# Filler matmuls on zeros inside the expert-affinity stage of the tensor engine

A Trainium2 kernel in raw Bass, reviewed for correctness before it was run.

## The reference

~~~python
import numpy as np
import jax
import jax.numpy as jnp
def _softmax(x, axis=-1):
    return jax.nn.softmax(x, axis=axis)
def _gelu(x):
    return jax.nn.gelu(x, approximate=True)
def _silu(x):
    return jax.nn.silu(x)
def _sigmoid(x):
    return jax.nn.sigmoid(x)
def _layernorm(x, axis=-1, eps=1e-05):
    m = jnp.mean(x, axis=axis, keepdims=True)
    v = jnp.var(x, axis=axis, keepdims=True)
    return (x - m) / jnp.sqrt(v + eps)
def _scatter_add(tgt, idx, src, axis=0):
    return tgt.at[idx].add(src)
def _segment_sum(src, seg, n):
    return jax.ops.segment_sum(src, seg, n)
kernel_name = 'mk_prb_d1_jaxref_r8_dc11f1'
def setup_inputs(seed: int=0):
    np.random.seed(seed)
    _w = jnp.asarray
    def _L0_attn_setup():
        import jax, jax.numpy as jnp
        import numpy as np
        D_MODEL = 128
        SCALE = float(np.sqrt(D_MODEL))
        key = jax.random.key(seed)
        k1, k2, k3 = jax.random.split(key, 3)
        input_data = jax.random.normal(k1, (4, 256, D_MODEL), dtype=jnp.float32)
        qk = jax.random.normal(k2, (D_MODEL, D_MODEL), dtype=jnp.float32) / SCALE
        ov = jax.random.normal(k3, (D_MODEL, D_MODEL), dtype=jnp.float32) / SCALE
        return {'input_data': input_data, 'qk': qk, 'ov': ov}
    _L0_attn_in = _L0_attn_setup()
    def _L0_ffn_setup():
        import jax, jax.numpy as jnp
        import numpy as np
        B, S, D, F, E = (8, 128, 128, 512, 8)
        EPS = 1e-05
        key = jax.random.key(seed)
        ks = jax.random.split(key, 4)
        s = 0.02
        return {'input_features': jax.random.normal(ks[0], (B, S, D), jnp.float32), 'centroids': jax.random.normal(ks[1], (E, D), jnp.float32) * 0.1, 'ln_g': jnp.ones((E, D), jnp.float32), 'ln_b': jnp.zeros((E, D), jnp.float32), 'w1': jax.random.normal(ks[2], (E, D, F), jnp.float32) * s, 'b1': jnp.zeros((E, F), jnp.float32), 'w2': jax.random.normal(ks[3], (E, F, D), jnp.float32) * s, 'b2': jnp.zeros((E, D), jnp.float32)}
    _L0_ffn_in = _L0_ffn_setup()
    _d = {'L0_attn_input_data': _L0_attn_in['input_data'], 'L0_attn_qk': _L0_attn_in['qk'], 'L0_attn_ov': _L0_attn_in['ov'], 'L0_ffn_centroids': _L0_ffn_in['centroids'], 'L0_ffn_ln_g': _L0_ffn_in['ln_g'], 'L0_ffn_ln_b': _L0_ffn_in['ln_b'], 'L0_ffn_w1': _L0_ffn_in['w1'], 'L0_ffn_b1': _L0_ffn_in['b1'], 'L0_ffn_w2': _L0_ffn_in['w2'], 'L0_ffn_b2': _L0_ffn_in['b2']}
    _x0 = _d['L0_attn_input_data']
    _d['L0_attn_input_data'] = jax.random.normal(jax.random.fold_in(jax.random.key(seed), 1), (2, 2048, 128), dtype=_x0.dtype)
    del _x0
    return _d
def reference(L0_attn_input_data, L0_attn_qk, L0_attn_ov, L0_ffn_centroids, L0_ffn_ln_g, L0_ffn_ln_b, L0_ffn_w1, L0_ffn_b1, L0_ffn_w2, L0_ffn_b2):
    def _L0_attn_ref(input_data, qk, ov):
        import jax, jax.numpy as jnp
        import numpy as np
        D_MODEL = 128
        SCALE = float(np.sqrt(D_MODEL))
        S = input_data.shape[1]
        scores = jnp.einsum('bsd,de,bte->bst', input_data, qk, input_data) / SCALE
        causal = jnp.tril(jnp.ones((S, S), dtype=bool))
        scores = jnp.where(causal, scores, -jnp.inf)
        attn = jax.nn.softmax(scores, axis=-1)
        return jnp.einsum('bst,btd,de->bse', attn, input_data, ov)
    def _L0_ffn_ref(input_features, centroids, ln_g, ln_b, w1, b1, w2, b2):
        import jax, jax.numpy as jnp
        import numpy as np
        B, S, D, F, E = (8, 128, 128, 512, 8)
        EPS = 1e-05
        x = input_features.reshape(-1, D)
        aff = jax.lax.stop_gradient(x @ centroids.T)
        eid = jnp.argmax(aff, axis=-1)
        alpha = jax.nn.sigmoid(jnp.sum(x * centroids[eid], axis=-1, keepdims=True))
        mu = jnp.mean(x, axis=-1, keepdims=True)
        var = jnp.mean((x - mu) ** 2, axis=-1, keepdims=True)
        xn = (x - mu) * jax.lax.rsqrt(var + EPS)
        xln = xn * ln_g[eid] + ln_b[eid]
        onehot = jax.nn.one_hot(eid, E, dtype=x.dtype)
        ffn = jnp.zeros_like(x)
        for e in range(E):
            h = jax.nn.relu(xln @ w1[e] + b1[e])
            ffn = ffn + onehot[:, e:e + 1] * (h @ w2[e] + b2[e])
        out = x + alpha * ffn
        return out.reshape(input_features.shape)
    x = L0_attn_input_data
    xn = _layernorm(x, axis=-1)
    x = x + _L0_attn_ref(xn, L0_attn_qk, L0_attn_ov) + _L0_ffn_ref(xn, L0_ffn_centroids, L0_ffn_ln_g, L0_ffn_ln_b, L0_ffn_w1, L0_ffn_b1, L0_ffn_w2, L0_ffn_b2)
    return x
_drawn_inputs = setup_inputs
def setup_inputs(seed=0):
    import zlib
    import numpy as np
    out = dict(_drawn_inputs(seed))
    spreads = {'L0_ffn_ln_g': (1.0, 0.6),
     'L0_ffn_ln_b': (0.0, 2.0),
     'L0_ffn_b1': (0.0, 0.635),
     'L0_ffn_b2': (0.0, 0.1)}
    factors = {}
    for name, (base, spread) in spreads.items():
        noise = np.random.default_rng([zlib.crc32(name.encode()), seed]).standard_normal(out[name].shape)
        drawn = base * np.exp(spread * noise) if base else spread * noise
        out[name] = jnp.asarray(drawn.astype(out[name].dtype))
    for name, factor in factors.items():
        out[name] = (out[name] * factor).astype(out[name].dtype)
    return out
~~~

## The kernel before

This version passed the check below.

Parts that the change does not touch are left out, as marked.

~~~python
import concourse.bass as bass
from concourse import mybir
from contextlib import ExitStack
F32 = mybir.dt.float32
F16 = mybir.dt.float16
BF16 = mybir.dt.bfloat16
I32 = mybir.dt.int32
U8 = mybir.dt.uint8
U32 = mybir.dt.uint32
ALU = mybir.AluOpType
ACT = mybir.ActivationFunctionType
AX = mybir.AxisListType
P = 128
EPS = 1e-5
W_SCALE = 16.0
QK_SCALE = 64.0
SHIFT = 32.0
MASK = -1e30
def flat(ap):
    return ap.rearrange("p a b -> p (a b)")
GT = 4
BG = 4
STEP0 = [0, 4, 12, 24]
STEPS = 40
def step_of(n):
    b, k = divmod(n, STEPS)
    g = max(i for i in range(BG) if STEP0[i] <= k)
    return b, g, k - STEP0[g]
def entries(text):
    return [(word.split(".")[0],) + tuple(int(k) for k in word.split(".")[1:]) for word in text.split()]
ORDER = entries("""
VAR.0.1 VAR.1.2 LE.0.1 MISC WU C0 C1 C2 T.0 W1.0 W1.1 BIASa RN.0.1 RN.1.2 RN.2.3 BASE.0 RN.3.4 BASE.1 BASE.2 Vl.0 T.1
C0a C1a LE.1.2 C2a AE.0 Ta.0 AE.1 AE.2 AE.3 AE.4 W1h.0 W1h.1 Ta.1 LE.2.3 Vf.0 Qa.0 Qa.1 W1l.0 AE.5 LE.3.4 Va.0 Vf.1
W1l.1 ROW.0.1 C1v C2v BIAS Tl.0 ROW.1.2 VAR.2.3 Tl.1 VAR.3.4 RN.4.8 BASE.3 W2l.0 W2l.1 BASE.4 BASE.5 BASE.6 COL0
BASE.7 W2l.2 W2l.3 W2l.4 S.0 S.1 S.2 S.3 S.4 S.5 S.6 S.7 Ql.0 Ql.1 VAR.4.8 V.0 W1b.0 W1b.1 Q.0 Q.1 V.1 M.0.0.0.0
MR.0.0.0.0 M.0.0.1.0 MR.0.0.1.0 W1.2 W1.3 M.0.0.3.0 MR.0.0.3.0 W1b.2 W1b.3 M.0.0.2.0 MR.0.0.2.0 RM.0.0 T.2 M.0.1.1.0
MR.0.1.1.0 Tl.2 W1.4 M.0.1.3.1 MR.0.1.3.1 M.0.1.0.1 MR.0.1.0.1 M.0.1.1.1 MR.0.1.1.1 XA.2 W1h.2 W1h.3 W1l.2 LE.4.8 Ta.2
W1l.3 W1l.4 M.0.1.2.1 MR.0.1.2.1 Q.2 M.0.1.3.0 MR.0.1.3.0 Ql.2 M.0.1.2.0 MR.0.1.2.0 W1.5 ROW.4.8 SH.0.0 W1h.4 XA.3
Qa.2 XA.5 SHa.0.0 W2.0 W2.1 W2.2 EX.0 W1h.5 EX.1 EX.2 XA.7 SHa.0.1 EX.3 W2.3 W2.4 R2a M.0.1.0.0 MR.0.1.0.0 RM.0.1
M.0.2.3.1 MR.0.2.3.1 X.0 M.0.2.1.1 MR.0.2.1.1 M.0.2.2.0 MR.0.2.2.0 X.1 X.2 M.0.2.1.0 MR.0.2.1.0 M.0.2.2.1 MR.0.2.2.1
W1l.5 X.3 M.0.2.3.2 MR.0.2.3.2 SH.0.1 R2 Ta.3 Ta.4 Ta.5 EX.4 EX.5 Ta.6 Ta.7 Qa.3 P.0 M.0.2.0.1 M.0.2.1.2 MR.0.2.0.1
P.1 MR.0.2.1.2 M.0.2.0.0 MR.0.2.0.0 X.4 X.5 M.0.2.0.2 MR.0.2.0.2 M.0.2.3.0 MR.0.2.3.0 R2n T.3 T.4 T.5 X.6 P.2 T.6 T.7
Tl.3 Tl.4 Tl.5 QT.0.0.0 Tl.6 Tl.7 Q.3 X.7 Ql.3 M.0.2.2.2 MR.0.2.2.2 RM.0.2 X.8 P.3 M.0.3.1.0 MR.0.3.1.0 M.0.3.3.1
MR.0.3.3.1 M.0.3.2.0 MR.0.3.2.0 QT.0.0.1 AFF.0 M.0.3.1.1 MR.0.3.1.1 AFF.1 CH.0 CH.1 P.4 P.5 P.6 M.0.3.0.3 MR.0.3.0.3
V.2 X.9 X.10 M.0.3.3.2 MR.0.3.3.2 P.7 X.11 CNT SIG SH.0.2 M.0.3.3.3 PL Sl.0 MR.0.3.3.3 QT.0.1.0 QT.0.1.1 P.8 X.12 P.9
P.10 P.11 M.0.3.0.1 MR.0.3.0.1 M.0.3.1.3 MR.0.3.1.3 X.13 X.14 X.15 X.16 X.17 P.12 M.0.3.2.2 MR.0.3.2.2 Sl.1 P.13 P.14
M.0.3.2.3 MR.0.3.2.3 M.0.3.0.2 MR.0.3.0.2 M.0.3.1.2 MR.0.3.1.2 P.15 M.0.3.3.0 MR.0.3.3.0 X.18 M.0.3.0.0 MR.0.3.0.0
P.16 M.0.3.2.1 Sl.2 MR.0.3.2.1 V.3 V.4 V.5 X.19 V.6 V.7 X.20 P.17 Q.4 P.18 P.19 W2.5 W2.6 PICK EX.6 EX.7 EX.8 EX.9
Vf.2 SGa Va.1 Sh.0 Va.2 SHa.0.2 EX.10 EX.11 EX.12 EX.13 EX.14 Sh.1 Sh.2 Sh.3 Sh.4 Sh.5 EX.15 EX.16 EX.17 Va.3 Va.4
Va.5 Va.6 Va.7 EX.18 EX.19 EX.20 Qa.4 Sh.6 Sh.7 EX.21 EX.22 EX.23 SHa.0.3 EH.24 EX.24 Qa.5 Qa.6 EH.25 EX.25 EH.26
EX.26 EH.27 EX.27 EH.28 EX.28 EH.29 EX.29 SHa.1.0 AE.6 EH.30 EX.30 EH.31 AE.7 EX.31 EH.32 EX.32 EH.33 EX.33 EH.34
EX.34 EH.35 EX.35 EH.36 EX.36 EH.37 EX.37 EH.38 EH.39 EX.38 EX.39 SHa.1.1 EH.40 EX.40 EH.41 EX.41 EH.42 EX.42 W1h.6
EH.43 EX.43 EH.44 EX.44 EH.45 EX.45 EH.46 Qa.7 EX.46 Vl.1 Vl.2 Vl.3 Vl.4 Vl.5 RM.0.3 Vl.6 Sl.3 Sl.4 BLK Sl.5 Vl.7
M.1.0.3.0 X.21 MR.1.0.3.0 Ql.4 X.22 REG X.23 SH.0.3 P.20 P.21 P.22 M.1.0.1.0 MR.1.0.1.0 P.23 M.1.0.0.0 MR.1.0.0.0 X.24
QT.0.2.0 QT.0.2.1 M.1.0.2.0 MR.1.0.2.0 XL.24 Ql.5 Ql.6 SC.0 SC.1 SC.2 SC.3 SC.4 SC.5 SC.6 SC.7 SC.8 SC.9 SC.10 SC.11
SC.12 SC.13 SC.14 SC.15 SC.16 SC.17 SC.18 SC.19 SC.20 SC.21 SC.22 SC.23 SC.24 SC.25 SC.26 SC.27 SC.28 SC.29 SC.30
SC.31 W2l.5 W2l.6 W2l.7 Q.5 Q.6 X.25 X.26 M.1.1.2.0 RM.1.0 XL.25 MR.1.1.2.0 X.27 X.28 M.1.1.1.0 M.1.1.0.1 MR.1.1.1.0
MR.1.1.0.1 P.24 PB.24 P.25 M.1.1.3.1 MR.1.1.3.1 X.29 M.1.1.1.1 PB.25 XL.26 XL.27 MR.1.1.1.1 M.1.1.3.0 MR.1.1.3.0 XL.28
Sl.6 P.26 PB.26 SH.1.0 P.27 PB.27 M.1.1.2.1 X.30 M.1.1.0.0 MR.1.1.0.0 XL.29 MR.1.1.2.1 XL.30 P.28 P.29 M.1.2.2.1
RM.1.1 MR.1.2.2.1 X.31 PB.28 PB.29 X.32 X.33 P.30 PB.30 M.1.2.0.2 X.34 M.1.2.3.1 P.31 P.32 PB.31 PB.32 XL.31 Sl.7
XL.32 XL.33 XL.34 MR.1.2.3.1 MR.1.2.0.2 M.1.2.1.0 X.35 P.33 PB.33 P.34 PB.34 XL.35 XL.36 XL.37 MR.1.2.1.0 X.36 X.37
M.1.2.3.0 MR.1.2.3.0 P.35 P.36 X.38 X.39 SH.1.1 PB.35 PB.36 XL.38 XL.39 P.37 M.1.2.1.2 MR.1.2.1.2 P.38 P.39 PB.37
M.1.2.2.0 X.40 MR.1.2.2.0 M.1.2.2.2 M.1.2.0.1 X.41 X.42 QT.0.3.0 MR.1.2.2.2 QT.0.3.1 PB.38 PB.39 X.43 W1.6 P.40 P.41
PB.40 PB.41 X.44 X.45 X.46 P.42 P.43 PB.42 PB.43 Q.7 M.1.2.0.0 M.1.2.1.1 X.47 XL.40 XL.41 MR.1.2.0.1 XL.42 XL.43 W1l.6
QT.1.0.0 QT.1.0.1 MR.1.2.0.0 XL.44 XL.45 Ql.7 XL.46 XL.47 P.44 P.45 PB.44 X.48 PB.45 P.46 P.47 M.1.2.3.2 MR.1.2.3.2
MR.1.2.1.1 RM.1.2 XL.48 XL.49 XL.50 PB.46 X.49 X.50 PB.47 W1.7 X.51 P.48 P.49 PB.48 M.1.3.1.3 M.1.3.0.1 EH.47 EX.47
EH.48 EX.48 EH.49 EH.50 EX.49 EX.50 W1h.7 EH.51 EX.51 W2.7 RE.0 RE.1 RE.2 YS.0 RE.3 RE.4 RE.5 YS.1 RE.6 RE.7 YS.2 RE.8
RE.9 YS.3 RE.10 RE.11 RE.12 YS.4 YS.5 RE.13 RE.14 RE.15 YS.6 RE.16 RE.17 YS.7 RE.18 RE.19 YS.8 RE.20 RE.21 RE.22 RE.23
YS.9 YS.10 RE.24 RE.25 RE.26 YS.11 RE.27 RE.28 RE.29 YS.12 YS.13 RE.30 YS.14 SHa.1.2 RE.31 RE.32 RE.33 RE.34 YS.15
RE.35 RE.36 RE.37 YS.16 RE.38 YS.17 W1l.7 XL.51 QT.1.1.0 QT.1.1.1 PB.49 P.50 P.51 PB.50 M.1.3.3.0 PB.51 HI.0 HI.1 HI.2
OUT.0 OUT.1 HI.3 OUT.2 HI.4 HI.5 LO.0 LO.1 LO.2 MR.1.3.0.1 LO.3 MR.1.3.3.0 MR.1.3.1.3 LO.4 LO.5 LO.6 LO.7 LO.8 LO.9
LO.10 OUT.3 HI.6 M.1.3.1.0 OUT.4 HI.7 OUT.5 HI.8 M.1.3.0.3 OUT.6 M.1.3.0.2 HI.9 OUT.7 HI.10 OUT.8 HI.11 OUT.9 HI.12
OUT.10 OUT.11 HI.13 MR.1.3.1.0 LO.11 MR.1.3.0.3 LO.12 LO.13 LO.14 LO.15 LO.16 LO.17 MR.1.3.0.2 OUT.12 HI.14 HI.15
OUT.13 M.1.3.3.3 HI.16 M.1.3.0.0 OUT.14 HI.17 OUT.15 OUT.16 HI.18 HI.19 LO.18 LO.19 LO.20 LO.21 MR.1.3.0.0 LO.22
MR.1.3.3.3 LO.23 LO.24 LO.25 LO.26 LO.27 LO.28 LO.29 LO.30 OUT.17 HI.20 OUT.18 OUT.19 HI.21 OUT.20 HI.22 HI.23
M.1.3.3.2 MR.1.3.3.2 OUT.21 HI.24 OUT.22 HI.25 OUT.23 HI.26 OUT.24 HI.27 OUT.25 SH.1.2 HI.28 OUT.26 HI.29 M.1.3.2.2
OUT.27 HI.30 OUT.28 OUT.29 HI.31 HI.32 OUT.30 HI.33 LO.31 LO.32 LO.33 M.1.3.2.0 MR.1.3.2.0 OUT.31 HI.34 LO.34
M.1.3.1.2 MR.1.3.1.2 MR.1.3.2.2 LO.35 LO.36 LO.37 OUT.32 HI.35 OUT.33 OUT.34 HI.36 HI.37 LO.38 M.1.3.2.1 MR.1.3.2.1
M.1.3.3.1 MR.1.3.3.1 OUT.35 HI.38 X.52 M.1.3.1.1 OUT.36 OUT.37 OUT.38 M.1.3.2.3 MR.1.3.1.1 MR.1.3.2.3 RM.1.3 X.53 X.54
X.55 P.52 PB.52 SH.1.3 P.53 PB.53 X.56 P.54 P.55 PB.54 X.57 X.58 P.56 PB.55 PB.56 X.59 P.57 PB.57 X.60 X.61 P.58 PB.58
X.62 P.59 PB.59 P.60 X.63 P.61 PB.60 X.64 PB.61 P.62 P.63 PB.62 X.65 X.66 XL.52 XL.53 XL.54 XL.55 XL.56 XL.57 XL.58
XL.59 XL.60 XL.61 XL.62 XL.63 XL.64 XL.65 XL.66 XL.67 XL.68 XL.69 Y.6 Y.7 QT.1.2.0 XL.70 Y.0 Y.1 XL.71 XL.72 XL.73 Y.2
Y.3 XL.74 Y.4 Y.5 XL.75 XL.76 XL.77 QT.1.2.1 XL.78 XL.79 EH.52 EX.52 EH.53 EX.53 EH.54 YS.18 EH.55 EX.54 EH.56 EX.55
EX.56 EH.57 EX.57 EH.58 EH.59 EX.58 EX.59 YS.19 EH.60 EX.60 SHa.1.3 EH.61 EX.61 EH.62 EX.62 EH.63 EX.63 EH.64 EX.64
EH.65 EX.65 EH.66 EX.66 EH.67 EX.67 EH.68 EX.68 EH.69 EX.69 EH.70 EX.70 EH.71 EH.72 EX.71 EX.72 EH.73 EX.73 EH.74
EX.74 EH.75 EX.75 EH.76 EX.76 PB.63 X.67 P.64 P.65 PB.64 PB.65 X.68 X.69 P.66 PB.66 P.67 X.70 PB.67 P.68 X.71 X.72
SO.0 SO.1 SO.2 SO.3 SO.4 SO.5 SO.6 SO.7 SO.8 SO.9 SO.10 SO.11 SO.12 SO.13 SO.14 SO.15 SO.16 SO.17 SO.18 SO.19 SO.20
SO.21 SO.22 SO.23 SO.24 SO.25 SO.26 SO.27 SO.28 SO.29 SO.30 SO.31 SO.32 SO.33 SO.34 SO.35 SO.36 SO.37 PB.68 P.69 PB.69
P.70 X.73 PB.70 P.71 P.72 X.74 PB.71 X.75 X.76 PB.72 P.73 PB.73 P.74 PB.74 X.77 X.78 P.75 PB.75 P.76 PB.76 X.79 EH.77
EX.77 EH.78 EX.78 P.77 PB.77 P.78 P.79 PB.78 EH.79 EX.79 QT.1.3.0 QT.1.3.1 SO.38 PB.79
""")
BANKED = ("T", "Q", "V", "W1", "M", "SH", "AFF", "CNT")
def build(nc, x, qk, ov, cent, ln_g, ln_b, w1, b1, w2, b2, sorted_x, sorted_y, out):
    B, S, D = x.shape
    E, _, F = w1.shape
    assert D == P and B == 2 and S == BG * GT * P and E & (E - 1) == 0
    N = B * S
    NT = N // P
    GW = GT * P
    NG = N // GW
    BT = S // P
    FC = F // P
    FT = 2
    NS = NT + E - 1
    NP = (NS + FT - 1) // FT
    HB = 3
    R = 3
    RW = 3
    RW1 = 4
    BY_ACT = (2, 3, 5, 7)
    N_RN_DVE = 1
    X_FIRST, W_FIRST = 2, 4
    SCALE = float(D) ** -0.5
    N_EARLY = 9
    N_FILL = 6
    N_WARM = 24
    FULL = 3
    LOW_BY_TENSOR = 4
    N_CONST = N_EARLY + 6
    SLOTS = 32
    TURNED = 12
    TURNS = 4
    LANDINGS = 8
    SENT = 4
    DUMPS = 4
    APART = 3
    IDLE = 600
    KF = 6
    ROW = P + 2
    WEIGHT, TOKEN = P, P + 1
    Y_FIRST = (6, 7)
    LAST_ROWS = Y_FIRST + tuple(g for g in range(8) if g not in Y_FIRST)
    FST = KF // BG * STEPS + STEP0[KF % BG]
    x_t = x.rearrange("b (t p) d -> p (b t) d", p=P)
    out_t = out.rearrange("b (t p) d -> p (b t) d", p=P)
    with ExitStack() as ctx:
        def sb(name, shape, dt=F32):
            return ctx.enter_context(nc.sbuf_tensor(name, shape, dt))
        def sem(name):
            return ctx.enter_context(nc.semaphore(name))
        x_sb = sb("x_sb", [P, NT, P])
        xn = sb("xn", [P, NT, ROW])
        xs = xn
        yg = xn
        kT_hi = sb("kT_hi", [P, N], F16)
        kT_lo = sb("kT_lo", [P, N], F16)
        qT_hi = sb("qT_hi", [P, N], F16)
        qT_lo = sb("qT_lo", [P, N], F16)
        v_full = sb("v_full", [P, FULL * GT, P + 1])
        v_hi = sb("v_hi", [P, NT, P + 2], F16)
        v_lo = sb("v_lo", [P, NT, P], F16)
        w1_raw = sb("w1_raw", [P, RW1, F])
        w2_raw = sb("w2_raw", [P, RW, F])
        b1_sb = sb("b1_sb", [2 * E, F])
        b1_hi = sb("b1_hi", [2 * E, F], F16)
        b1_hl = sb("b1_hl", [P, F], F16)
        lower_half = sb("lower_half", [P, 1])
        choice = sb("choice", [P, E])
        pick = sb("pick", [P, E, P], F16)
        pick_first = sb("pick_first", [P, E, P], F16)
        w1_hl = sb("w1_hl", [P, E, 2 * F], F16)
        w2_hl = sb("w2_hl", [P, E, 2 * F], F16)
        b2_sb = sb("b2_sb", [2 * E, P])
        b2_hi = sb("b2_hi", [2 * E, P], F16)
        b2_hl = sb("b2_hl", [P, P], F16)
        small = sb("small", [3 * 8, P])
        smallT = sb("smallT", [P, E])
        gainT = sb("gainT", [P, 2 * E])
        cent_hi = sb("cent_hi", [P, E], F16)
        cent_lo = sb("cent_lo", [P, E], F16)
        qk_sb = sb("qk_sb", [P, P])
        ov_sb = sb("ov_sb", [P, P])
        ov_hi = sb("ov_hi", [P, P], F16)
        ov_lo = sb("ov_lo", [P, P], F16)
        U_sb = sb("U_sb", [P, P])
        G_hi = sb("G_hi", [P, P], F16)
        G_lo = sb("G_lo", [P, P], F16)
        A_e = sb("A_e", [P, E, P])
        ident = sb("ident", [P, P])
        ident16 = sb("ident16", [P, P], F16)
        minus16 = sb("minus16", [P, P], F16)
        CT = sb("CT", [P, P])
        onesf = sb("onesf", [P, P])
        ones16 = sb("ones16", [P, P], F16)
        upper = sb("upper", [P, P], F16)
        late_keys = sb("late_keys", [P, GW], BF16)
        masked = sb("masked", [P, GT * (GT + 1) // 2 * P], F16)
        mask_kq = sb("mask_kq", [P, P], BF16)
        stats = sb("stats", [P, NT, 6])
        mv = sb("mv", [P, NT, 2])
        ve = sb("ve", [P, NT])
        eps = sb("eps", [P, 1])
        logs = sb("logs", [P, NT])
        r1 = sb("r1", [P, NT])
        mr = sb("mr", [P, NT])
        r2 = sb("r2", [P, NT])
        nt = sb("nt", [P, NT])
        nt1 = sb("nt1", [P, NT])
        col0 = sb("col0", [P, NT])
        amax = sb("amax", [P, NT])
        eneg = sb("eneg", [P, NT])
        alpha = sb("alpha", [P, NT])
        hit = sb("hit", [P, NT, E])
        rank_w = sb("rank_w", [P, E])
        onehot16 = sb("onehot16", [P, NT, E], F16)
        onehot_group = sb("onehot_group", [P, NG, E], F16)
        below = sb("below", [P, NT, E])
        tiles_f = sb("tiles_f", [P, E])
        ahead = sb("ahead", [P, E, E])
        ahead_n = sb("ahead_n", [P, E, E])
        base = sb("base", [P, E])
        base_rows = sb("base_rows", [P, E])
        posf = sb("posf", [P, NT])
        pos = sb("pos", [P, NT], U32)
        slot = sb("slot", [1, NS, E])
        slot_hit = sb("slot_hit", [1, NS, E])
        tile_ef = sb("tile_ef", [1, NS])
        tile_e = sb("tile_e", [1, NS + 4], I32)
        zero = sb("zero", [P, DUMPS, 2 * ROW], F16)
        row_max = sb("row_max", [P, GT, BG])
        row_m = sb("row_m", [P, GT])
        neg_max = sb("neg_max", [P, GT, P], F16)
        p_sb = sb("p_sb", [P, R, GW])
        p_hi = sb("p_hi", [P, R, GW], F16)
        p_lo = sb("p_lo", [P, R, GW], F16)
        inv_den = sb("inv_den", [P, GT])
        xr = sb("xr", [P, NT, 2 * ROW], F16)
        h_hi = sb("h_hi", [P, HB, FC * P], F16)
        h_lo = sb("h_lo", [P, HB, FC * P], F16)
        idle = sb("idle", [1, IDLE])
        psum = ctx.enter_context(nc.psum_tensor("psum", [P, 8, 512], F32))
        bank = [psum[:, i, :] for i in range(8)]
        s_xin = [sem(f"s_xin{g}") for g in range(NG)]
        s_small = sem("s_small")
        s_win = sem("s_win")
        s_fill = sem("s_fill")
        s_c0p = sem("s_c0p")
        s_c0 = sem("s_c0")
        s_bias = sem("s_bias")
        s_w1l = [sem(f"s_w1l{u}") for u in range(RW1)]
        s_w2l = [sem(f"s_w2l{u}") for u in range(RW)]
        s_core = sem("s_core")
# ... lines 243 to 292 left out
        s_w2lo = sem("s_w2lo")
        s_affp = sem("s_affp")
        s_choose = sem("s_choose")
        s_aff = sem("s_aff")
# ... lines 297 to 336 left out
        SCORE = (0, 1, 2)
        HIDDEN = (0, 1, 2)
        OUTPUT = (3, 4)
        EARLY = (3, 4)
# ... lines 341 to 355 left out
        BY_DVE = [g for g in range(NG) if g not in BY_ACT]
# ... lines 357 to 392 left out
        LOADS = [(0,), (1,)] + [(k, k + 1) for k in range(2, NP, 2)]
# ... lines 394 to 411 left out
        N_FULL = STEP0[FULL]
# ... lines 413 to 416 left out
        def _(sp):
# ... lines 418 to 426 left out
            def clear_rows():
# ... lines 428 to 430 left out
                for k in range(DUMPS):
                    tiles = len(range(k, NS, DUMPS))
                    sp.dma_start(by_place[:, k:NS:DUMPS, :], zero[:, k:k + 1, :].bitcast(F32).broadcast_to([P, tiles, ROW])
                                 ).then_inc(s_zeroed, 16)
            def turn_rows(pairs):
# ... lines 436 to 492 left out
        def _(pool):
# ... lines 494 to 513 left out
            pool.wait_ge(s_zero, 1)
            pool.affine_select(out=minus16[:], in_=zero[:, 0, 0:P], compare_op=ALU.not_equal, fill=-W_SCALE, base=0,
                               pattern=row, channel_multiplier=-1).then_inc(s_const, 1)
            pool.affine_select(out=ident16[:], in_=onesf[:], compare_op=ALU.is_equal, fill=0.0, base=0,
                               pattern=row, channel_multiplier=-1).then_inc(s_const, 1)
            pool.memset(late_keys[:, 0:GW - P], 0.0).then_inc(s_const, 1)
            pool.affine_select(out=late_keys[:, GW - P:GW], in_=zero[:, 0, 0:P], compare_op=ALU.is_ge, fill=MASK, base=0,
                               pattern=[[-1, P]], channel_multiplier=1).then_inc(s_const, 1)
            pool.affine_select(out=mask_kq[:], in_=zero[:, 0, 0:P], compare_op=ALU.is_ge, fill=MASK, base=0,
                               pattern=row, channel_multiplier=-1).then_inc(s_const, 1)
            def rows_first(job):
                wait(pool, s_xnv, rows_ahead[job])
            def routing_constants():
                pool.memset(tile_e[:], 0).then_inc(s_const, 1)
                pool.iota(column(zero[:, :, 2 * TOKEN:2 * ROW].bitcast(I32)), pattern=[[P, DUMPS]], base=N,
                          channel_multiplier=1).then_inc(s_dump, 1)
                pool.iota(column(xr[:, :, 2 * TOKEN:2 * ROW].bitcast(I32)), pattern=[[P, NT]], base=0,
# ... lines 531 to 644 left out
        def _(v):
# ... lines 646 to 688 left out
            def choose_experts(h):
                on = slice(h * BT, (h + 1) * BT)
                wide = [P, BT, E]
                aff = bank[bank_of["AFF", h]][:, 0:BT * E].rearrange("p (t e) -> p t e", e=E)
                n = 4 * h
                v.wait_ge(s_affp, h + 1)
                v.wait_ge(s_const, N_CONST)
                v.tensor_reduce(amax[:, on], aff, AX.X, ALU.max).then_inc(s_choose, 1)
# ... lines 697 to 880 left out
            def lows(k):
                v.wait_ge(s_hhi, k + 1)
                v.scalar_tensor_tensor(out=h_lo[:, k % HB, :], in0=bank[HIDDEN[k % HB]], scalar=0.0,
                                       in1=h_hi[:, k % HB, :], op0=ALU.max, op1=ALU.subtract).then_inc(s_hlo, 1)
            v.memset(zero[:], 0.0).then_inc(s_zero, 1)
            v.memset(pick_first[:], 0.0).then_inc(s_fill, 1)
            v.memset(xn[:, :, 0:1], 1.0).then_inc(s_one, 1)
# ... lines 888 to 955 left out
                    a.activation(b2_hi[:], b2_sb[:], ACT.Copy, scale=lower_half[0:2 * E, :]).then_inc(s_bhi, 1)
                if kind == "PICK":
                    a.wait_ge(s_const, 3)
                    a.activation(pick[:], choice[:].unsqueeze(2).broadcast_to([P, E, P]), ACT.Copy,
                                 scale=W_SCALE).then_inc(s_pick, 1)
                if kind == "Ta":
                    g = job[1]
                    a.wait_ge(s_tp, g + 1)
                    a.activation(cols(kT_hi, g), bank[bank_of["T", g]][:], ACT.Copy).then_inc(s_khi, 1)
                if kind == "Qa":
                    g = job[1]
                    a.wait_ge(s_qp, g + 1)
                    a.activation(cols(qT_hi, g), bank[bank_of["Q", g]][:], ACT.Copy, scale=1.0 / QK_SCALE).then_inc(s_qhi, 1)
                if kind == "Vf":
                    g = job[1]
                    a.wait_ge(s_vp, g + 1)
                    a.activation(v_full[:, g * GT:(g + 1) * GT, 0:P],
                                 bank[bank_of["V", g]][:].rearrange("p (t d) -> p t d", d=P), ACT.Copy).then_inc(s_vfull, 1)
                if kind == "Va":
                    g = job[1]
                    on = slice(g * GT, (g + 1) * GT)
                    if g < FULL:
                        a.wait_ge(s_vfull, g + 1)
                        a.activation(v_hi[:, on, 0:P], v_full[:, on, 0:P], ACT.Copy).then_inc(s_vhi, 1)
                    else:
                        a.wait_ge(s_vp, g + 1)
                        a.activation(v_hi[:, on, 0:P], bank[bank_of["V", g]][:].rearrange("p (t d) -> p t d", d=P),
                                     ACT.Copy).then_inc(s_vhi, 1)
                if kind == "W1h":
                    e = job[1]
                    a.wait_ge(s_w1p, e + 1)
                    a.activation(w1_hl[:, e, 0:F], bank[bank_of["W1", e]][:], ACT.Copy, scale=1.0 / W_SCALE).then_inc(s_w1hi, 1)
                if kind == "W1l" and job[1] < LOW_BY_TENSOR:
                    e = job[1]
                    a.wait_ge(s_w1s, e + 1)
                    a.activation(w1_hl[:, e, F:2 * F], bank[bank_of["W1", e]][:], ACT.Copy, scale=1.0 / W_SCALE).then_inc(s_w1lo, 1)
                if kind == "W2":
                    e, u = job[1], job[1] % RW
                    a.wait_ge(s_w2l[u], 16 * (e // RW + 1))
                    a.activation(w2_raw[:, u, :], w2_raw[:, u, :], ACT.Copy, scale=W_SCALE).then_inc(s_w2s, 1)
                    a.wait_ge(s_w2s, e + 1)
                    a.activation(w2_hl[:, e, 0:F], w2_raw[:, u, :], ACT.Copy).then_inc(s_w2hi, 1)
                if kind == "SHa":
                    _, b, g = job
                    k = b * BG + g
                    a.wait_ge(s_negT, nth["SH", b, g] + 1)
                    a.wait_ge(s_qlo, k + 1)
                    a.activation(qT_hi[0:1, k * GW:(k + 1) * GW], bank[bank_of["SH", b, g]][0:1, :], ACT.Copy).then_inc(s_shift, 1)
                if kind == "EH":
                    exp_high(job[1])
                if kind == "EX":
                    exp_full(job[1])
                if kind == "Sh":
                    rows_high(job[1])
                if kind == "RE":
                    highs(job[1])
                if kind == "YS":
                    rows(job[1], job[1] % 2)
                if kind == "SGa":
                    a.wait_ge(s_choose, 8)
                    a.activation(eneg[:], amax[:], ACT.Exp, scale=-1.0 / QK_SCALE).then_inc(s_eneg, 1)
            def rows_high(g):
                on = slice(g * GT, (g + 1) * GT)
                a.wait_ge(s_scaled, g + 1)
                a.activation(xr[:, on, 0:P], xn[:, on, 0:P], ACT.Copy).then_inc(s_rhi, 1)
            def highs(k):
                a.wait_ge(s_z, k + 1)
                a.activation(h_hi[:, k % HB, :], bank[HIDDEN[k % HB]], ACT.Relu).then_inc(s_hhi, 1)
            def rows(k, u):
                tiles = min(FT, NS - k * FT)
                a.wait_ge(s_y, k + 1)
                a.wait_ge(s_xs[load_of[k] % LANDINGS], 16 * (load_of[k] // LANDINGS + 1))
                t = k * FT % SLOTS
                for i in range(tiles):
                    ins = a.activation(xs[:, t + i, 0:P], bank[OUTPUT[u]][:, i * P:(i + 1) * P], ACT.Copy,
                                       scale=xs[:, t + i, WEIGHT:TOKEN])
                ins.then_inc(s_ysb, 1)
            for job in ORDER:
                work(job)
        @block.tensor
        def _(pe):
            mm = pe.matmul
            def free_bank(job):
                if job_in_front[job] is not None:
                    pe.wait_ge(*freed(job_in_front[job]))
                return bank[bank_of[job]]
            def keys(job):
                g = job[1]
                at = free_bank(job)
                pe.wait_ge(s_one, 1)
                for t in range(GT):
                    pe.wait_ge(*normalised(g, t + 1))
                    m = pe.transpose(at[:, t * P:(t + 1) * P], xn[:, g * GT + t, 0:P], ident[:])
                m.then_inc(s_tp, 1)
            def queries(job):
                g = job[1]
                at = free_bank(job)
                pe.wait_ge(s_fold, 2)
                pe.wait_ge(s_klo, g + 1)
                mm(at[:], G_hi[:], cols(kT_hi, g), start=True, stop=False)
                mm(at[:], G_hi[:], cols(kT_lo, g), start=False, stop=False)
                mm(at[:], G_lo[:], cols(kT_hi, g), start=False, stop=True).then_inc(s_qp, 1)
            def values(job):
                g = job[1]
                at = free_bank(job)
                pe.wait_ge(s_ov, 1)
                pe.wait_ge(s_klo, g + 1)
                for t in range(GT):
                    hi, lo = (k[:, (g * GT + t) * P:(g * GT + t + 1) * P] for k in (kT_hi, kT_lo))
                    to = at[:, t * P:(t + 1) * P]
                    mm(to, hi, ov_hi[:], start=True, stop=False)
                    mm(to, hi, ov_lo[:], start=False, stop=False)
                    m = mm(to, lo, ov_hi[:], start=False, stop=True)
                m.then_inc(s_vp, 1)
            def affinities(job):
                h = job[1]
                at = free_bank(job)
                pe.wait_ge(s_fold, 2)
                pe.wait_ge(s_klo, BG * (h + 1))
                for t in range(BT):
                    hi, lo = (k[:, (h * BT + t) * P:(h * BT + t + 1) * P] for k in (kT_hi, kT_lo))
                    to = at[:, t * E:(t + 1) * E]
                    mm(to, hi, cent_hi[:], start=True, stop=False)
                    mm(to, hi, cent_lo[:], start=False, stop=False)
                    m = mm(to, lo, cent_hi[:], start=False, stop=True)
                m.then_inc(s_affp, 1)
            def counts(job):
                at = free_bank(job)
                pe.wait_ge(s_onehot, 2)
                pe.wait_ge(s_onehot_group, 2)
                mm(at[:, 0:NT * E], upper[:], flat(onehot16[:]), start=True, stop=False, skip_group_check=True)
                in_group = onehot16[:].rearrange("p (g t) e -> p g t e", t=GT)
                later = at[:, 0:NT * E].rearrange("p (g t e) -> p g t e", g=NG, e=E)
                for i in range(GT - 1):
                    mm(later[:, :, i + 1:GT, :], ones16[:], in_group[:, :, i:i + 1, :].broadcast_to([P, NG, GT - 1 - i, E]),
                       start=False, stop=False, skip_group_check=True)
                for g in range(NG):
                    t = (g + 1) * GT
                    to = at[:, t * E:(NT + 1) * E].rearrange("p (t e) -> p t e", e=E)
                    m = mm(to, ones16[:], onehot_group[:, g:g + 1, :].broadcast_to([P, NT + 1 - t, E]), start=False,
                           stop=(g == NG - 1), skip_group_check=True)
                m.then_inc(s_cnt, 1)
            def first_matrix(job):
                e, u = job[1], job[1] % RW1
                at = free_bank(job)
                if bank_of[job] in EARLY:
                    pe.wait_ge(s_fold, 2)
                pe.wait_ge(s_A, e + 2)
                pe.wait_ge(s_const, 4)
                pe.wait_ge(s_w1l[u], 16 * (e // RW1 + 1))
                mm(at[:], A_e[:, e, :], w1_raw[:, u, :], start=True, stop=False)
                pe.wait_ge(s_bhl, 1)
                mm(at[:], pick_first[:, e, :], b1_hl[:], start=False, stop=True).then_inc(s_w1p, 1)
            def first_matrix_low(e):
                pe.wait_ge(s_const, 5)
                pe.wait_ge(s_w1hi, e + 1)
                mm(bank[bank_of["W1", e]][:], minus16[:], w1_hl[:, e, 0:F], start=False, stop=True,
                   skip_group_check=True).then_inc(s_w1s, 1)
            def max_unit(job):
                _, b, g, i, c = job
                at = free_bank(job)
                w = (i + 1) * P if c == g else GW
                q = (b * BG + g) * GW + i * P
                k = b * S + c * GW
                pe.wait_ge(s_qhi, b * BG + g + 1)
                mm(at[:, 0:w], qT_hi[:, q:q + P], kT_hi[:, k:k + w], start=True, stop=True).then_inc(s_mm, 1)
            def shift(job):
                at = free_bank(job)
                pe.wait_ge(s_neg, nth["RM", job[1], job[2]] + 1)
                for i in range(GT):
                    m = mm(at[:, i * P:(i + 1) * P], neg_max[:, i, :], ident16[:], start=True, stop=True)
                m.then_inc(s_negT, 1)
            def scores(n):
                b, g, j = step_of(n)
                off, k = offset(n), b * BG + g
                at = bank[SCORE[n % R]]
                if FST <= n < FST + R:
                    pe.wait_ge(s_hlo, max(m for m in range(NS) if HIDDEN[m % HB] == SCORE[n % R]) + 1)
                else:
                    wait(pe, s_exp, n + 1 - R)
                if j == 0:
                    pe.wait_ge(s_qlo, k + 1)
                    pe.wait_ge(s_shift, nth["SHa", b, g] + 1)
                q = slice(k * GW + off, (k + 1) * GW)
                kk = slice(b * S + j * P, b * S + (j + 1) * P)
                diag = j >= g * GT
                mm(at[:, off:GW], kT_hi[:, kk], qT_hi[:, q], start=True, stop=False)
                mm(at[:, off:GW], kT_hi[:, kk], qT_lo[:, q], start=False, stop=False)
                m = mm(at[:, off:GW], kT_lo[:, kk], qT_hi[:, q], start=False, stop=not diag)
                if diag:
                    m = mm(at[:, off:off + P], ident16[:], mask_kq[:], start=False, stop=True)
                m.then_inc(s_sc, 1)
            def sums_of(n):
                b, g, j = step_of(n)
                to = [bank[sums(b, g)[i // 2]][:, i % 2 * (P + 1):(i % 2 + 1) * (P + 1)] for i in range(GT)]
                return to, range(offset(n) // P, GT), b * BT + j, [j == g * GT + i for i in range(GT)]
            def weighted(n):
                b, g, j = step_of(n)
                u, k = n % R, b * BG + g
                to, live, kt, last = sums_of(n)
                if n == 0:
                    pe.wait_ge(s_fill, N_FILL)
                    for front in last_early:
                        pe.wait_ge(*freed(front))
                if n == FST:
                    for front in before_late:
                        pe.wait_ge(*freed(front))
                if k == KF + 1 and j == 0:
                    pe.wait_ge(s_ysb, NP)
                if j == 0 and k < KF:
                    wait(pe, s_att, 2 * k)
                if j == 0 and k > KF + 1:
                    pe.wait_ge(s_att, 2 * (k - 1))
                if full(n):
                    if j % GT == 0:
                        pe.wait_ge(s_vfull, j // GT + 1)
                    pe.wait_ge(s_exp, n + 1)
                    for i in live:
                        m = mm(to[i], p_sb[:, u, i * P:(i + 1) * P], v_full[:, j, :], start=(j == 0 and i % 2 == 0),
                               stop=last[i], skip_group_check=True)
                    m.then_inc(s_pv, 1)
                    return
                if j % GT == 0:
                    pe.wait_ge(*halves_of_values(kt // GT))
                pe.wait_ge(s_exph, n - N_FULL + 1)
                for i in live:
                    w = p_hi[:, u, i * P:(i + 1) * P]
                    mm(to[i], w, v_hi[:, kt, 0:P + 1], start=(j == 0 and i % 2 == 0), stop=False, skip_group_check=True)
                    mm(to[i][:, 0:P], w, v_lo[:, kt, :], start=False, stop=False, skip_group_check=True)
            def weighted_low(n):
                u = n % R
                to, live, kt, last = sums_of(n)
                pe.wait_ge(s_plo, n - N_FULL + 1)
                for i in live:
                    m = mm(to[i], p_lo[:, u, i * P:(i + 1) * P], v_hi[:, kt, 0:P + 1], start=False,
                           stop=last[i], skip_group_check=True)
                m.then_inc(s_pv, 1)
            def work(job):
                kind = job[0]
                if kind == "WU":
                    pe.wait_ge(s_zero, 1)
                    for _ in range(N_WARM):
                        mm(bank[7][:, 0:2 * P], zero[:, 0, 0:P], zero[:, 0, 0:2 * P], start=True, stop=True)
                if kind == "C0":
                    pe.wait_ge(s_core, 5)
                    pe.wait_ge(s_small, 16 * 3)
                    pe.transpose(bank[0][:, 0:24], small[:], ident[0:24, 0:24]).then_inc(s_c0p, 1)
                if kind == "C1":
                    pe.wait_ge(s_win, 16 * 2)
                    mm(bank[1][:, 0:P], qk_sb[:], CT[:], start=True, stop=True)
                    mm(bank[2][:, 0:P], CT[:], ov_sb[:], start=True, stop=True).then_inc(s_c1p, 1)
# ... lines 1207 to 1298 left out
_INS = ['L0_attn_input_data', 'L0_attn_qk', 'L0_attn_ov', 'L0_ffn_centroids', 'L0_ffn_ln_g', 'L0_ffn_ln_b',
        'L0_ffn_w1', 'L0_ffn_b1', 'L0_ffn_w2', 'L0_ffn_b2']
def kernel(**inputs):
# ... lines 1302 to 1307 left out
    for name in _INS:
        a = _np.ascontiguousarray(inputs[name])
        arrays[f"in_{name}"] = a
        args.append(nc.dram_tensor(f"in_{name}", a.shape, _mybir.dt.from_np(a.dtype), kind="ExternalInput").ap())
    B, S, D = inputs['L0_attn_input_data'].shape
    E = inputs['L0_ffn_w1'].shape[0]
    rows = B * S + (E - 1) * 256
    args.append(nc.dram_tensor("sorted_x", (rows, 2 * D), _mybir.dt.float16, kind="Internal").ap())
    args.append(nc.dram_tensor("sorted_y", (rows, D), _mybir.dt.float32, kind="Internal").ap())
    args.append(nc.dram_tensor("out", (B, S, D), _mybir.dt.float32, kind="ExternalOutput").ap())
# ... lines 1318 to 1321 left out
~~~

## The change

The affinity stage issues many eight-column matmuls that leave the PE array lightly loaded, so the clock gate may drop to half rate before the larger matmuls that follow. After every `GT` tiles the change adds `N_KEEP = 3` matmuls of zeros, 256 columns wide, to keep the array busy. They write the half of the affinity bank that holds no result. The completion increment stays on the last real matmul, so the vector engine can start choosing experts without waiting for the filler.

~~~diff
--- before.py
+++ after.py
@@ -113,8 +113,9 @@
     SCALE = float(D) ** -0.5
     N_EARLY = 9
     N_FILL = 6
     N_WARM = 24
+    N_KEEP = 3
     FULL = 3
     LOW_BY_TENSOR = 4
     N_CONST = N_EARLY + 6
     SLOTS = 32
@@ -1077,9 +1078,13 @@
                     to = at[:, t * E:(t + 1) * E]
                     mm(to, hi, cent_hi[:], start=True, stop=False)
                     mm(to, hi, cent_lo[:], start=False, stop=False)
                     m = mm(to, lo, cent_hi[:], start=False, stop=True)
-                m.then_inc(s_affp, 1)
+                    if t == BT - 1:
+                        m.then_inc(s_affp, 1)
+                    if t % GT == GT - 1:
+                        for _ in range(N_KEEP):
+                            mm(at[:, 2 * P:4 * P], zero[:, 0, 0:P], zero[:, 0, 0:2 * P], start=True, stop=True)
             def counts(job):
                 at = free_bank(job)
                 pe.wait_ge(s_onehot, 2)
                 pe.wait_ge(s_onehot_group, 2)
~~~

## The check

The check is the build for the chip, then a run in the instruction-level simulator with its race detector on. The run must end, and the outputs must be finite and agree with the reference within bounds. The ways it can end:

A. it passes
B. a data race: two accesses to the same memory (SBUF, PSUM or DRAM) that nothing orders, a PSUM bank conflict among them
C. a semaphore race: a wait that different increments can meet, or an increment or clear that is not ordered with a wait and can change what the wait sees
D. deadlock or hang: instructions wait on each other for ever, whether the build finds the cycle, the simulator stops, or the run times out
E. NaN or inf turns up in an output or on the way
F. wrong values: finite, but they differ from the reference by more than the check allows
G. a read of memory that was never written or still holds another tile's data, or an access out of bounds
H. the build refuses the kernel: no space, an operand or instruction that the hardware rules do not allow, or a check of the builder such as low-precision accumulation
I. the chip stops the program with an error

## The review, before the run

**Who writes and reads the affinity bank.** The real products go to `at[:, t * E:(t + 1) * E]`, which is columns 0 to 127 for `BT = 16` and `E = 8`. The filler goes to `at[:, 2 * P:4 * P]`, columns 256 to 511 of the same 2 KiB bank and on all 128 partitions. The vector engine reads columns 0 to 127 in `choose_experts`, starting with `v.tensor_reduce(amax[:, on], aff, AX.X, ALU.max)`. Its guards are `v.wait_ge(s_affp, h + 1)` and a wait on constants.

**Order of the filler against that read.** At `t = 15` both new conditions hold: `t == BT - 1` and `15 % 4 == 3`. The code attaches `m.then_inc(s_affp, 1)` to the last real matmul and only then issues three more matmuls into the bank. Twelve filler matmuls are issued per job. The first nine precede the increment and are covered by PE order. The last three come after it, and `s_affp` says nothing about them.

**Job 0.** ORDER reads `AFF.0 M.0.3.1.1 MR.0.3.1.1 AFF.1 CH.0 CH.1`. If `MR.0.3.1.1` is the vector-engine reduction of `M.0.3.1.1`, it precedes `CH.0` on that engine and waits for a PE matmul issued after `AFF.0`'s filler. That orders job 0 by accident.

**Job 1.** After `AFF.1` there is no such link. `CH.0` depends on `s_affp >= 1` and `CH.1` on `s_affp >= 2`. The second increment fires before the three trailing matmuls. No visible wait between them names later PE work.

**Timing for job 1.** `AFF.1` has 48 small matmuls at roughly 25 ns and 12 fillers at roughly 107 ns warm, about 2.5 µs. The vector engine has one 512-column reduction and a few short operations in that time, so it plausibly already waits at `CH.1`. The trailing filler lasts about 320 ns warm, or twice that cold. The first read can fall inside that window.

**Disjoint columns do not help.** The Trainium skill's PSUM page says that TensorE writing and VectorE reading one bank and quadrant together is a collision, also at disjoint columns, and that guarding must be by bank. The other jobs that take their bank through `free_bank` and `freed` hand it over whole. The change breaks that discipline at its tail.

**Accumulation bits.** Each filler has `start=True` and clears the bank's bits, but every tile's three-matmul group has already ended with `stop=True`. The next tile starts with `start=True`. Data already written stays, as it did when each tile's own start cleared the bits. No value changes.

**The `zero` operand.** PE reads `zero[:, 0, 0:2 * P]`, elements 0 to 255. The Pool iota writes from `2 * TOKEN = 258`, so the bytes are disjoint. PE waited for `s_zero` in the warm-up. This is safe.

**Reuse of the bank.** The next job in the bank is written by PE in program order, after the filler, and still waits through `freed`. This is safe.

**Counts.** `s_affp` rises once per job, to 2 in all, as before. The filler increments nothing, so there is no deadlock and no semaphore race.

**Shapes.** The filler is fp16 by fp16, 128 by 256, and its output lies within 512 fp32 columns of one bank. `N_KEEP` is in scope. The build has nothing to refuse.

**Numerics.** Filler results are zeros that nobody reads. In the simulator the affinities are unchanged.

**Least trusted place.** The three filler matmuls issued after `m.then_inc(s_affp, 1)` in `AFF.1`, against the reads of `CH.1`. Incrementing on the last filler, or omitting filler after the last group, would close it.

A 7%, B 87%, C 1%, D 1%, E 0.5%, F 1%, G 1%, H 1%, I 0.5%

Forecast: B

## The result

The version failed with a data race.

~~~text
PsumBankConflict: PSUM bank conflict (core 0): DVE READ(psum) and the earlier PE WRITE(psum) both use PSUM bank 5, partitions 0-31, and nothing orders them: the earlier instruction is PE instruction #311 and engine DVE is only synchronized with PE instructions through #308. Two engines may not access one 2048-byte PSUM bank within the same 32-partition quadrant at the same time, reads included and whether or not their bytes overlap (here partitions 0-127 on PE and 0-127 on DVE): the bank is one single-ported RAM per partition and the hardware does not arbitrate. On trn2 the NEFF runs to completion and NRT reports TRAINIUM_NC_ERROR_TYPE_PSUM_COLLISION (NRT_EXEC_COMPLETED_WITH_ERR, code 1004), a colliding read can return corrupted data and a colliding Activation or DVE write is mostly dropped; measured for every pairing of a PE write, an Activation read or write and a DVE read or write in one block, clean across quadrants and across banks. Order the two with a semaphore wait, or put them on different banks. (neuron-cc's scheduler fences such pairs, in a pass concourse does not run; Tile serializes the accesses to each PSUM bank.)
Prior Instruction I-3172 :  PE Matmult out=[dt.float32@psum_set+2816:[[4096, 128], [1, 256]]] in=[dt.float16@zero_set:[[1040, 128], [1, 256]], dt.float16@zero_set:[[1040, 128], [1, 128]]] start_tensor_calc=True stop_tensor_calc=True tile_size=(128, 128) tile_position=(0, 0) 
Current Instruction I-1195 : DVE TensorReduce wait:S[s_const]>=15 out=[dt.float32@amax_set+16:[[32, 128], [1, 16]]] in=[dt.float32@psum_set+2560:[[4096, 128], [8, 16], [1, 8]]] op=AluOpType.max axis=AxisListType.X  update:S[s_choose]++1
~~~

## The repair

A later version passed the same check. Against the failing version:

~~~diff
--- before.py
+++ after.py
@@ -108,19 +108,19 @@
     RW = 3
     RW1 = 4
     BY_ACT = (2, 3, 5, 7)
     N_RN_DVE = 1
     X_FIRST, W_FIRST = 2, 4
     SCALE = float(D) ** -0.5
     N_EARLY = 9
     N_FILL = 6
     N_WARM = 24
-    N_KEEP = 3
+    N_KEEP = 4
     FULL = 3
     LOW_BY_TENSOR = 4
     N_CONST = N_EARLY + 6
     SLOTS = 32
     TURNED = 12
     TURNS = 4
     LANDINGS = 8
     SENT = 4
     DUMPS = 4
@@ -1073,23 +1073,22 @@
                 at = free_bank(job)
                 pe.wait_ge(s_fold, 2)
                 pe.wait_ge(s_klo, BG * (h + 1))
                 for t in range(BT):
                     hi, lo = (k[:, (h * BT + t) * P:(h * BT + t + 1) * P] for k in (kT_hi, kT_lo))
                     to = at[:, t * E:(t + 1) * E]
                     mm(to, hi, cent_hi[:], start=True, stop=False)
                     mm(to, hi, cent_lo[:], start=False, stop=False)
                     m = mm(to, lo, cent_hi[:], start=False, stop=True)
-                    if t == BT - 1:
-                        m.then_inc(s_affp, 1)
-                    if t % GT == GT - 1:
+                    if t % GT == GT - 1 and t < BT - 1:
                         for _ in range(N_KEEP):
                             mm(at[:, 2 * P:4 * P], zero[:, 0, 0:P], zero[:, 0, 0:2 * P], start=True, stop=True)
+                m.then_inc(s_affp, 1)
             def counts(job):
                 at = free_bank(job)
                 pe.wait_ge(s_onehot, 2)
                 pe.wait_ge(s_onehot_group, 2)
                 mm(at[:, 0:NT * E], upper[:], flat(onehot16[:]), start=True, stop=False, skip_group_check=True)
                 in_group = onehot16[:].rearrange("p (g t) e -> p g t e", t=GT)
                 later = at[:, 0:NT * E].rearrange("p (g t e) -> p g t e", g=NG, e=E)
                 for i in range(GT - 1):
                     mm(later[:, :, i + 1:GT, :], ones16[:], in_group[:, :, i:i + 1, :].broadcast_to([P, NG, GT - 1 - i, E]),
~~~

## Which parts matter

Each of these was run through the same check:

- only the part of the repair at lines 117 to 117 (from `N_KEEP = 3`) of the failing version: failed with a data race, as before
- only the part of the repair at lines 1082 to 1087 (from `if t == BT - 1:`) of the failing version: passed the check

## Why

**Fault.** In the failing version the completion increment comes before the last filler matmuls:

`if t == BT - 1:`
`m.then_inc(s_affp, 1)`
`if t % GT == GT - 1:`

At `t = 15` both conditions hold, because `BT = 16` and `15 % 4 == 3`. The increment is attached to the third matmul of tile 15. The loop `for _ in range(N_KEEP):` then issues three more matmuls into `at[:, 2 * P:4 * P]`. The nine earlier fillers precede the increment in PE order, so the wait covers them. The last three it does not cover.

**How the message arises.** The tool's offsets are in elements. Bank 5 begins at 5 × 512 = 2560. The PE write at `psum_set+2816` is therefore column 256 of bank 5, which is the filler's `2 * P`. The DVE read at `psum_set+2560`, with 16 by 8 elements, is columns 0 to 127 of the same bank.

The output `amax_set+16` is `amax[:, on]` with `h = 1`, so the reader is the first reduction of `CH.1`. Its guards are `v.wait_ge(s_affp, h + 1)` and `v.wait_ge(s_const, N_CONST)`, where `N_CONST` is 9 + 6 = 15, as the tool prints.

The vector engine is synchronized with PE through #308, and the conflicting write is #311. PE instructions #309, #310 and #311 come after #308, which matches three fillers after an increment on #308. The write and the read share the bank and the quadrants, and no wait orders them. The columns are disjoint, but the rule goes by bank and quadrant.

**Repair.** The part at lines 1082 to 1087 passes alone, and `N_KEEP = 4` alone fails as before. Within the passing part, the condition `t < BT - 1` does the work. Fillers now follow only tiles 3, 7 and 11, so all of them come before the matmul that carries the increment.

Moving `m.then_inc(s_affp, 1)` below the loop does not change which matmul carries it. No filler assigns `m`, so `m` is still tile 15's last product. That split inside the part is read from the code; the two edits were not run separately.

This is a cure and does not merely silence the check. When `s_affp` rises, PE has no more writes to that bank in this job.

`N_KEEP = 4` is no part of the cure. It keeps the filler total at 12 per job, as three groups of four in place of four groups of three. By itself it lengthens the uncovered tail from three matmuls to four.

Keeping the last group and attaching the increment to its final matmul should also order the two. That is not run.

**Not settled.** No conflict was reported at `CH.0`, which comes earlier in the vector engine's order. That agrees with a link through `MR.0.3.1.1`, but the bodies of `MR` are left out. Whether the fillers help the clock gate is not shown.

## On a chip

It can do harm on a chip whenever the tail filler and the reduction overlap in time. The Trainium skill's PSUM page reports a measured collision for a TensorE write against a VectorE read in one bank and quadrant, even at disjoint columns: the run ends with status 1004 and the read can return wrong data, which here could corrupt `amax` and so the choice of experts. No chip run of this kernel is shown, so how often the two would overlap is unknown.

## The review in hindsight

The review was right about the letter, the mechanism and the job. The deciding step was to split the filler by its place relative to the increment: "The first nine precede the increment and are covered by PE order. The last three come after it, and `s_affp` says nothing about them."

The second deciding step was not to accept the disjoint column ranges as separation, since the hazard is per bank and quadrant. It then separated the two jobs through ORDER and put the fault at `AFF.1` against `CH.1`. The tool's `amax_set+16` and its gap from #308 to #311 confirm that.

The timing paragraph argues from estimated durations that the read "can fall inside that window". The message states the conflict as missing order ("nothing orders them"), so that estimate was not needed for the forecast. The link for job 0 was properly marked with an "If", as the code for `MR` is left out.

## What to carry to other kernels

When instructions are added to an engine's stream as filler, find the matmul that carries the completion increment and check that nothing after it writes the same PSUM bank before the reader is done. Unused columns of a bank are not a separate resource, because a PE write and a VectorE read in one bank and quadrant conflict even at disjoint columns. A group of fillers emitted every few trips needs its own check on the last trip, where it may fall behind the signal.
